# A change to a kernel

A Trainium2 kernel in raw Bass. Each change is traced through the code before it is run; then its result is given, and at the end why.

## The inputs

From the reference program:

~~~python
kernel_name = 'mk_gnn_resnorm_d4_gnn_r32_a80f78'
~~~

The reference program's inputs, by name, type and shape:

~~~text
x: float32 [3125, 128]
src: int32 [100000]
dst: int32 [100000]
edge_attr_64: float32 [100000, 64]
edge_weight: float32 [100000]
node_type_100: int32 [3125]
L0_gnn_Ws: float32 [5, 128, 128]
L0_gnn_bs: float32 [5, 128]
L1_gnn_W1: float32 [128, 128]
L1_gnn_as1: float32 [4, 32]
L1_gnn_ad1: float32 [4, 32]
L1_gnn_b1: float32 [128]
L1_gnn_W2: float32 [128, 128]
L1_gnn_as2: float32 [4, 32]
L1_gnn_ad2: float32 [4, 32]
L1_gnn_b2: float32 [128]
L1_gnn_W3: float32 [128, 128]
L1_gnn_as3: float32 [1, 128]
L1_gnn_ad3: float32 [1, 128]
L1_gnn_b3: float32 [128]
L2_gnn_emb: float32 [100, 128]
L2_gnn_Wd: float32 [64, 128]
L2_gnn_bd: float32 [128]
L2_gnn_Wc: float32 [256, 128]
L2_gnn_bc: float32 [128]
L3_gnn_W1: float32 [128, 128]
L3_gnn_b1: float32 [128]
L3_gnn_W2: float32 [128, 128]
L3_gnn_b2: float32 [128]
~~~

## The kernel

This version passes the check below. Parts that the changes do not touch are left out, as marked.

~~~python
from contextlib import ExitStack
import numpy as np
import concourse.bass as bass
from concourse import mybir
P = 128
N, E, D = 3125, 100000, 128
NB = -(-N // P)
NP_ = NB * P
T = 784
EP = P * T
SLOTS = 4
CT = 14
CT0 = 7
NRBF, NTYPE = 64, 100
SKIP = 1 << 20
BIG = 3.0e38
GB = 3
NG = -(-NB // GB)
NL0 = 5
GE = 4
NGRP = EP // (GE * P)
NITEM = NGRP + NB - 1
IPP = T // CT - 1
NSLOT = (NL0 - 1) * IPP
NBANK = -(-NB // 4)
assert NITEM <= NSLOT and T % CT == 0
CSCALE = 2.0 ** 40
GSZ, SSZ = 1904, 1904
PASSES = [dict(kind="first", H=0, RW=2 * D, W=D, CT=CT0)]
PASSES += [dict(kind="max", H=0, RW=D, W=D, CT=CT) for _ in range(NL0 - 1)]
PASSES += [dict(kind="gat", H=h, RW=D + 2 * h, W=D + 2 * h, CT=CT) for h in (4, 4)]
NPASS = len(PASSES)
# ... lines 33 to 37 left out
CF = 8
NDENSE = 11
DENSE_OF_PASS = [0, 1, 2, 3, 4, 5, 6]
GAT3 = 7
POST = [range(0, 4), range(4, 7), range(7, NG)]
WIDTH = [D] * 5 + [D + 8, D + 8, D + 2] + [D] * 3
def program(nc, A, out):
    fp32, i32, i16, bf16 = mybir.dt.float32, mybir.dt.int32, mybir.dt.int16, mybir.dt.bfloat16
    ALU, ACT, AX = mybir.AluOpType, mybir.ActivationFunctionType, mybir.AxisListType
    ctx = ExitStack()
    with ctx:
        def sb(name, shape, dt=fp32):
            return ctx.enter_context(nc.sbuf_tensor(name, shape, dt))
        def sem(name):
            return ctx.enter_context(nc.semaphore(name))
        def dram(name, shape):
            return nc.dram_tensor(name, shape, fp32, kind="Internal").ap()
# ... lines 55 to 64 left out
        G = [G_all[:, b * GSZ:(b + 1) * GSZ] for b in range(SLOTS)]
        S_all = sb("S_all", [P, SLOTS * SSZ])
        S = [S_all[:, b * SSZ:(b + 1) * SSZ] for b in range(SLOTS)]
        X = sb("X", [P, NB, D])
        XRES = sb("XRES", [P, NB, D])
        R = sb("R", [P, NB * (D + 8)])
        Hx = sb("Hx", [P, NB * (D + 8)])
        dst_i = Hx[:, 0:T].bitcast(i32)
        xT = sb("xT", [P, NP_])
        aggT = sb("aggT", [P, NP_])
        AGG = S_all[:, 0:NB * D].rearrange("p (b d) -> p b d", d=D)
        ad_e = sb("ad_e", [P, 4, NP_ // 4])
        ident = sb("ident", [P, P])
        shift = sb("shift", [P, P])
        wrap = sb("wrap", [P, P])
        WR = sb("WR", [P, NDENSE + 1, D + 8])
        bias = sb("bias", [P, NDENSE, D])
# ... lines 82 to 112 left out
        nodes = sb("nodes", [P, 16, NB])
# ... lines 114 to 117 left out
        V = sb("V", [P, P + 1])
# ... lines 119 to 121 left out
        DD = sb("DD", [4, 2, P])
        EE = sb("EE", [4, 2, P])
        prevm = sb("prevm", [4, P])
        denT = sb("denT", [4, P])
        FX = sb("FX", [P, D + 8])
# ... lines 127 to 141 left out
        PS = ctx.enter_context(nc.psum_tensor("PS", [P, 8, 512], fp32))
        (N_CNT, N_END, N_START, N_DEG, N_HAS, N_DINV, N_P, N_T0, N_T1, N_FREE, N_HI, N_BLK) = range(12)
        (N_POS, N_MAX, N_ROW1, N_ROW2, N_NEG, N_SELF, N_INV, N_E1) = (N_CNT, N_END, N_START, N_P, N_T0, N_T1, N_FREE, N_HI)
        def nd(i):
            return nodes[:, i, :]
        setup_in = sem("setup_in")
        ready_const = sem("ready_const")
        chain_v = sem("chain_v")
# ... lines 150 to 158 left out
        p_ready = sem("p_ready")
        cnt_ready = sem("cnt_ready")
        start_ps = sem("start_ps")
        nodes_ready = sem("nodes_ready")
        fix_ready = sem("fix_ready")
        deg_ready = sem("deg_ready")
        dinv_root = sem("dinv_root")
# ... lines 166 to 174 left out
        xT_ps = sem("xT_ps")
        xT_sb = sem("xT_sb")
        h_ps = sem("h_ps")
        h_sb = sem("h_sb")
# ... lines 179 to 214 left out
        item_idx = sem("item_idx")
# ... lines 216 to 220 left out
        hi_ps = sem("hi_ps")
# ... lines 222 to 255 left out
        out_stored = sem("out_stored")
        def rows(buf, w):
            return buf[:, 0:NB * w].rearrange("p (b w) -> p b w", w=w)
        def node_rows(ap):
            return ap.rearrange("(b p) w -> p b w", p=P)
        def blocks(g):
            return range(GB * g, min(NB, GB * g + GB))
        def span(g):
            return slice(blocks(g)[0], blocks(g)[-1] + 1)
        def src_of(d):
            return XRES if d in (0, 5, 8, 9) else X
        def g_rows(b, ps):
            return G[b][:, 0:ps["CT"] * ps["RW"]].rearrange("p (t w) -> p t w", w=ps["RW"])
        def s_rows(b, ps):
            return S[b][:, 0:ps["CT"] * ps["W"]].rearrange("p (t w) -> p t w", w=ps["W"])
        def s_cf(b):
            return S[b][:, CT0 * D:2 * CT0 * D].rearrange("p (t w) -> p t w", w=D)
        def ps_rows(bank, g, w):
            return PS[:, bank, 0:w * len(blocks(g))].rearrange("p (b w) -> p b w", w=w)
        def psum_row():
            return PS[:, 0:7, :].rearrange("p k c -> p (k c)")[:, 0:NP_]
        def kind_max(ps):
            return ps["kind"] == "max"
        def tail_bank(ps):
            return NBANK if kind_max(ps) else 6
        def adj_slot(q):
            def slot(r):
                return (r - NB) % 2 if NB <= r < 2 * NB else (r % SLOTS if r < NB else (r - 2 * NB) % SLOTS)
            return slot(q), sum(slot(r) == slot(q) for r in range(q + 1))
        def adj_tile(q):
            slot = adj_slot(q)[0]
            return (G_all, S_all)[slot // 2][:, (slot % 2) * NP_:(slot % 2 + 1) * NP_]
        def adj_wait(eng, q):
            slot, n = adj_slot(q)
            eng.wait_ge(adj_in[slot], 16 * n)
        block = ctx.enter_context(nc.Block())
        N_SETUP = 0
        @block.sync
        def _(sp):
            nonlocal N_SETUP
            def load(dst, src):
                nonlocal N_SETUP
                N_SETUP += 1
                sp.dma_start(dst, src).then_inc(setup_in, 16)
# ... lines 300 to 323 left out
            def load_ea(c, b):
                sp.dma_start(ea[b][:, :], ea_view[:, bass.ds(c * CT0 * NRBF, CT0 * NRBF)]).then_inc(ea_in[b], 16)
# ... lines 326 to 332 left out
            for k, ps in enumerate(PASSES):
                ct, w, H, base = ps["CT"], ps["W"], ps["H"], ps["slot_base"]
                d = DENSE_OF_PASS[k]
                for g in range(NG):
                    sp.wait_ge(h_sb, NG * d + g + 1)
                    sp.dma_start(node_rows(table[ps["RW"]])[:, span(g), 0:WIDTH[d]], rows(Hx, WIDTH[d])[:, span(g), :]).then_inc(table_stored, 16)
                if H:
                    j = k - 5
# ... lines 341 to 344 left out
                def store_block(item):
                    blk = sp.value_load(item_blk[0:1, bass.ds(item, 1)], min_val=0, max_val=NB - 1)
                    ends = sp.value_load(item_last[0:1, bass.ds(item, 1)], min_val=0, max_val=1)
                    sp.wait_ge(item_added, NBANK * item + NBANK)
                    sp.dma_start(adj.rearrange("(b p) d -> p b d", p=P)[:, :, bass.ds(blk * P, P)],
                                 counts.rearrange("p (b d) -> p b d", d=P), cond=ends).then_inc(item_stored, 16)
                def store(i, last=False):
                    for b in range(SLOTS):
                        c = i * SLOTS + b
# ... lines 354 to 387 left out
            for g in range(NG):
# ... lines 389 to 391 left out
                if full:
                    sp.dma_start(out[a:a + full * P, :].rearrange("(b p) d -> p b d", p=P), X[:, blocks(g)[0]:blocks(g)[0] + full, :]).then_inc(out_stored, 16)
                    n_out += 1
                if n % P:
                    sp.dma_start(out[a + full * P:a + n, :], X[0:n % P, blocks(g)[0] + full, :]).then_inc(out_stored, 16)
                    n_out += 1
            sp.wait_ge(out_stored, 16 * n_out)
        @block.gpsimd
        def _(gp):
            count = 0
            def link(ins):
                nonlocal count
                count += 1
                ins.then_inc(chain_g, 1)
                gp.wait_ge(chain_g, count)
            link(nc.gpsimd.memset(ident[:, :], 0.0))
            link(nc.gpsimd.memset(shift[:, :], 0.0))
# ... lines 409 to 414 left out
            C = D // 4
# ... lines 416 to 421 left out
            link(nc.gpsimd.affine_select(out=head_rows[:, :], in_=head_rows[:, :], compare_op=ALU.is_ge, fill=0.0,
                                         base=C - 1, pattern=[[-1, P]], channel_multiplier=C))
            link(nc.gpsimd.iota(small[:, 0:1], pattern=[[0, 1]], base=0, channel_multiplier=T, allow_small_or_imprecise_dtypes=True))
            link(nc.gpsimd.iota(nd(N_BLK), pattern=[[1, NB]], base=0, channel_multiplier=0, allow_small_or_imprecise_dtypes=True))
            nc.gpsimd.iota(nval[:, :], pattern=[[P, NB]], base=0, channel_multiplier=1,
                           allow_small_or_imprecise_dtypes=True).then_inc(ready_const, 1)
            def gather(dst, src, ix, s):
                gp.indirect_dma_start(out=dst, out_offset=None, in_=src,
                                      in_offset=bass.IndirectOffsetOnAxis(ap=ix, axis=0)).then_inc(s, 16)
            gp.wait_ge(setup_in, 16 * N_SETUP)
            for b in range(NB):
                gather(AGG[:, b, :], A["L2_gnn_emb"], ztype[:, b:b + 1], emb_rows)
            gp.wait_ge(p_ready, 1)
            for b in range(NB):
                if b >= SLOTS:
                    gp.wait_ge(ends_used, b - SLOTS + 1)
                gather(G[b % SLOTS][:, 0:T].bitcast(i32), A["dst"].rearrange("(p t) -> p t", t=T),
                       nodes_i[:, 2, b:b + 1], ends_rows[b % SLOTS])
            gp.wait_ge(ends_used, NB)
            gp.wait_ge(nodes_ready, 1)
            for k, ps in enumerate(PASSES):
                ct, w, H, base, rw = ps["CT"], ps["W"], ps["H"], ps["slot_base"], ps["RW"]
                if k == 0:
                    gp.wait_ge(emb_stored, 16)
                if H:
                    gp.wait_ge(zero_stored, 16)
                    hv = rows(Hx, rw)
                    for b in range(NB):
                        if b % GB == 0:
                            gp.wait_ge(h_sb, NG * DENSE_OF_PASS[k] + b // GB + 1)
                        gp.indirect_dma_start(out=starts_ad[H], out_offset=bass.IndirectOffsetOnAxis(ap=nodes_i[:, 1, b:b + 1], axis=0),
                                              in_=hv[:, b, D + H:D + 2 * H], in_offset=None,
                                              bounds_check=EP - 1, oob_is_err=False).then_inc(ad_scattered, 16)
                gp.wait_ge(table_stored, 16 * NG * (k + 1))
                if H:
                    gather(ad0[:, 0:rw], table[rw], edge_i[:, 2:3], ad_first)
                def gathers(i, first=False):
                    for b in range(SLOTS):
                        gr = g_rows(b, ps)
                        if not (first and k == 0):
                            gp.wait_ge(chunk_done[b], base + i)
                        gp.wait_ge(idx_staged[b], base + i + 1)
                        gp.sem_inc(go, 1)
                        for t in range(ct):
                            gather(gr[:, t, :], table[rw], idx[b][:, t:t + 1], gathered[b])
                gathers(0, first=True)
                with gp.Fori(1, ps["ITER"]) as i:
                    gathers(i)
                seams = [(runs[w], FX)] + ([(runs_cf, FX2)] if ps["kind"] == "first" else [])
                n0 = k + (1 if k else 0)
                for b in range(SLOTS):
                    stored = 16 * (base + ps["ITER"] + PASSES[0]["ITER"])
                    gp.wait_ge(run_stored[b], stored)
                for r, fx in seams:
                    gather(fx[:, 0:w], r, edge_i[:, 0:1], fix_in)
                gp.wait_ge(fix_new, k + 1)
                for r, fx in seams:
                    gp.indirect_dma_start(out=r, out_offset=bass.IndirectOffsetOnAxis(ap=edge_i[:, 1:2], axis=0),
                                          in_=fx[:, 0:w], in_offset=None,
                                          bounds_check=EP - 1, oob_is_err=False).then_inc(fix_out, 16)
                gp.wait_ge(fix_out, 16 * (n0 + len(seams)))
                rv = rows(R, w)
                for b in range(NB):
                    gather(rv[:, b, :], runs[w], nodes_i[:, 0, b:b + 1], end_in[b // GB])
                if k == 0:
                    for b in range(NB):
                        gather(AGG[:, b, :], runs_cf, nodes_i[:, 0, b:b + 1], cf_in)
                    gp.wait_ge(item_idx, 1)
                    for q, name in enumerate(("src", "dst")):
                        edges = A[name].rearrange("(g e) -> g e", e=GE * P)
                        for half, m in ((0, P), (1, NSLOT - P)):
                            gather(rows_a[2 * q + half][0:m, :].bitcast(i32), edges, edge_i[0:m, 3 + half:4 + half], item_rows)
                    nc.gpsimd.iota(iota_n, pattern=[[1, NP_]], base=0, channel_multiplier=0).then_inc(iota_ready, 1)
            gp.wait_ge(min_ready, 1)
            nc.gpsimd.memset(den_sum, 0.0).then_inc(den_clear, 1)
            gp.wait_ge(den_clear, 1)
            for m in range(NB):
                gp.wait_ge(pair_w, m + 1)
                if m:
                    gp.wait_ge(pair_den, m)
                nc.gpsimd.tensor_tensor(den_sum, den_sum, soft_w[m % 3], ALU.add).then_inc(pair_den, 1)
        @block.scalar
        def _(act):
            act.wait_ge(setup_in, 16 * N_SETUP)
            act.wait_ge(cos_arg, 1)
            nc.scalar.activation(gate[:, :], gate[:, :], ACT.Sin).then_inc(cos_done, 1)
            n_w = 0
            def weight(dst, src):
                nonlocal n_w
                n_w += 1
                act.wait_ge(w_ps, n_w)
                nc.scalar.copy(dst, src).then_inc(w_sb, 1)
            for l in range(NL0):
                weight(WR[:, l, 0:D], PS[:, 4, 0:D])
            for j, h in enumerate((4, 4, 1)):
                weight(wT[:, :], PS[:, 4, 0:D])
                weight(WR[:, 5 + j, D:D + 2 * h], PS[:, 4, 0:2 * h])
            act.wait_ge(deg_ready, 1)
            nc.scalar.activation(nd(N_T0), nd(N_T0), ACT.Sqrt).then_inc(dinv_root, 1)
            def transposed(dst, ps_sem, sb_sem, g, n0):
                m = P * len(blocks(g))
                act.wait_ge(ps_sem, n0 + g + 1)
                if g == 0 and sb_sem is xT_sb and n0:
                    act.wait_ge(h_ps, n0)
                nc.scalar.copy(dst[:, GB * P * g:GB * P * g + m], PS[:, g % 2, 0:m]).then_inc(sb_sem, 1)
            n_tail = n_fix = n_ln = 0
            def norms(d=None):
                nonlocal n_ln
                for g in range(NG + 1):
                    if g < NG:
                        act.wait_ge(ln_var, n_ln + g + 1)
                        nc.scalar.activation(mv[:, span(g), 1], mv[:, span(g), 1], ACT.Sqrt).then_inc(ln_std, 1)
                    if g and d is not None:
                        transposed(xT, xT_ps, xT_sb, g - 1, NG * d)
                n_ln += NG
            def layer_function(f, k, g):
                act.wait_ge(agg_ready, NG * (k if k < NL0 - 1 else k - 1) + g + 1)
                nc.scalar.activation(X[:, span(g), :], X[:, span(g), :], f).then_inc(x_ready, 1)
                transposed(xT, xT_ps, xT_sb, g, NG * (k + 1))
            def stage(ct, i, b):
                nc.scalar.copy(idx[b][:, 0:ct], src_i[:, bass.ds((i * SLOTS + b) * ct, ct)]).then_inc(idx_staged[b], 1)
            for b in range(SLOTS):
                stage(CT0, 0, b)
            for g in range(NG):
                transposed(xT, xT_ps, xT_sb, g, 0)
            for k, ps in enumerate(PASSES):
                ct, H, base, kind = ps["CT"], ps["H"], ps["slot_base"], ps["kind"]
                gbase = ps["gath_base"]
                def chunk_work(i):
                    for b in range(SLOTS):
                        c = i * SLOTS + b
                        if kind == "first":
                            act.wait_ge(ea_ps, c + 1)
                            if not (isinstance(i, int) and c < 2):
                                act.wait_ge(filt_ps, c - 1)
                            for hf, m in ((0, 4), (1, 3)):
                                ins = nc.scalar.copy(eaT[0:NRBF, b % 2, hf * 512:hf * 512 + m * P], PS[0:NRBF, hf, 0:m * P])
                            ins.then_inc(ea_sb, 1)
                        if kind == "gat":
                            act.wait_ge(soft_arg, (k - 5) * SLOTS * ps["ITER"] + c + 1)
                            nc.scalar.activation(pc[:, :, :, 0:H], dc[:, :, :, 0:H], ACT.Exp).then_inc(soft_exp, 1)
                        act.wait_ge(gathered[b], gbase + 16 * ct * (i + 1))
                        stage(ct, i + 1, b)
                chunk_work(0)
# ... lines 566 to 569 left out
                for b in range(SLOTS):
                    c = i * SLOTS + b
                    if kind == "first":
                        act.wait_ge(ea_ps, c + 1)
                        act.wait_ge(filt_ps, c - 1)
                        for hf, m in ((0, 4), (1, 3)):
                            ins = nc.scalar.copy(eaT[0:NRBF, b % 2, hf * 512:hf * 512 + m * P], PS[0:NRBF, hf, 0:m * P])
                        ins.then_inc(ea_sb, 1)
                    if kind == "gat":
                        act.wait_ge(soft_arg, (k - 5) * SLOTS * ps["ITER"] + c + 1)
                        nc.scalar.activation(pc[:, :, :, 0:H], dc[:, :, :, 0:H], ACT.Exp).then_inc(soft_exp, 1)
                    act.wait_ge(gathered[b], gbase + 16 * ct * (i + 1))
                    if k + 1 < NPASS:
                        stage(PASSES[k + 1]["CT"], 0, b)
                if kind == "gat":
                    n_tail += 1
                    act.wait_ge(tail_arg, n_tail)
                    nc.scalar.activation(EE[0:H, :, :], DD[0:H, :, :], ACT.Exp).then_inc(tail_exp, 1)
                    n_fix += 1
                    act.wait_ge(fix_arg, n_fix)
                    nc.scalar.activation(fxe[:, :, 0:H], fxm[:, 0:2, 0:H], ACT.Exp).then_inc(fix_exp, 1)
                    for q, groups in enumerate(POST):
                        act.wait_ge(post_arg, len(POST) * (k - 5) + q + 1)
                        cs = slice(span(groups[0]).start * H, span(groups[-1]).stop * H)
                        nc.scalar.activation(na[:, 4:6, cs], na[:, 2:4, cs], ACT.Exp).then_inc(post_exp, 1)
# ... lines 595 to 604 left out
            for j in range(2):
                act.wait_ge(rows_ps, j + 1)
                nc.scalar.copy(dst_row[j], psum_row()).then_inc(rows_sb, 1)
            act.wait_ge(rows_sb, 2)
            hx = rows(Hx, WIDTH[GAT3])
            for m in range(NB):
                if m >= 2:
                    act.wait_ge(pair_max, m - 1)
                if m >= 3:
                    act.wait_ge(pair_mm, m - 2)
                    act.wait_ge(pair_den, m - 2)
                nc.scalar.activation(pos_exp[m % 2], dst_row[0], ACT.Exp, bias=hx[:, m, D:D + 1])
                nc.scalar.activation(soft_w[m % 3], dst_row[1], ACT.Exp, bias=nodes[:, N_NEG, m:m + 1]).then_inc(pair_exp, 1)
            act.wait_ge(pair_mm, NB)
            act.wait_ge(pair_max, NB)
            nc.scalar.copy(xT[:, :], psum_row()).then_inc(acc_sb, 1)
            act.wait_ge(self_arg, 1)
            nc.scalar.activation(nd(N_SELF), nd(N_SELF), ACT.Exp).then_inc(self_exp, 1)
            norms()
# ... lines 624 to 626 left out
            for r in range(2):
                act.wait_ge(gcn_ps, r + 1)
                nc.scalar.copy(xT[:, :], psum_row()).then_inc(gcn_sb, 1)
                if r == 0:
                    for g in range(NG):
# ... lines 632 to 634 left out
        def _(pe):
            pe.wait_ge(ready_const, 1)
            pe.wait_ge(part_ready, 1)
            nc.tensor.matmul(PS[:, 5, 0:P], small[:, 1:2].to_broadcast([P, P]), ident[:, :], start=True, stop=True)
            nc.tensor.matmul(PS[:, 5, P:P + 1], shift[:, :], small[:, 1:2], start=True, stop=True).then_inc(part_rows, 1)
            pe.wait_ge(flag_ready, 1)
            nc.tensor.matmul(PS[:, 5, 2 * P:3 * P], small[:, 8:9].to_broadcast([P, P]), ident[:, :], start=True, stop=True).then_inc(flag_rows, 1)
            pe.wait_ge(setup_in, 16 * N_SETUP)
            n_w = 0
            def weight(ins):
                nonlocal n_w
                n_w += 1
                ins.then_inc(w_ps, 1)
                pe.wait_ge(w_sb, n_w)
            for l in range(NL0):
                weight(nc.tensor.transpose(PS[:, 4, 0:D], w_raw[:, l, :], ident[:, :]))
            pe.wait_ge(att_ready, 1)
            for j, h in enumerate((4, 4, 1)):
                weight(nc.tensor.transpose(PS[:, 4, 0:D], WR[:, 5 + j, 0:D], ident[:, :]))
                weight(nc.tensor.matmul(PS[:, 4, 0:2 * h], wT[:, :], att_m[:, j, 0:2 * h], start=True, stop=True))
            pe.wait_ge(cnt_ready, 1)
            nc.tensor.matmul(PS[:, 6, 0:NB], shift[:, :], nd(N_CNT), start=True, stop=False)
            nc.tensor.matmul(PS[:, 6, 0:NB], wrap[:, :], nd(N_T1), start=False, stop=True).then_inc(start_ps, 1)
            nc.tensor.matmul(PS[:, 5, 0:NB], ident[:, P - 1:P].to_broadcast([P, P]), nd(N_CNT), start=True, stop=True).then_inc(hi_ps, 1)
            def dense(d):
                src, w = src_of(d), WIDTH[d]
                for g in range(NG):
                    if d:
                        pe.wait_ge(x_ready, NG * (d - 1) + g + 1)
                    if g >= 2:
                        pe.wait_ge(xT_sb, NG * d + g - 1)
                    for n, b in enumerate(blocks(g)):
                        ins = nc.tensor.transpose(PS[:, g % 2, n * P:(n + 1) * P], src[:, b, :], ident[:, :])
                    ins.then_inc(xT_ps, 1)
                    if g:
                        product(d, g - 1)
                product(d, NG - 1)
            def product(d, g):
                w = WIDTH[d]
                pe.wait_ge(xT_sb, NG * d + g + 1)
                if NG * d + g >= 2:
                    pe.wait_ge(h_sb, NG * d + g - 1)
                for n, b in enumerate(blocks(g)):
                    o = PS[:, 2 + (NG * d + g) % 2, n * w:(n + 1) * w]
                    ins = nc.tensor.matmul(o, xT[:, b * P:(b + 1) * P], WR[:, d, 0:w], start=True, stop=(d != CF))
                    if d == CF:
                        ins = nc.tensor.matmul(o, aggT[:, b * P:(b + 1) * P], WR[:, NDENSE, 0:w], start=False, stop=True)
                ins.then_inc(h_ps, 1)
            for k, ps in enumerate(PASSES):
                H, kind, w = ps["H"], ps["kind"], ps["W"]
                dense(DENSE_OF_PASS[k])
                if k == 1:
                    pe.wait_ge(cf_ready, 1)
                    for g in range(NG):
                        if g >= 2:
                            pe.wait_ge(aggT_sb, g - 1)
                        for n, b in enumerate(blocks(g)):
                            ins = nc.tensor.transpose(PS[:, g % 2, n * P:(n + 1) * P], AGG[:, b, :], ident[:, :])
                        ins.then_inc(aggT_ps, 1)
                    pe.wait_ge(aggT_sb, NG)
                    pe.wait_ge(h_sb, 2 * NG)
                    pe.wait_ge(item_f, 1)
                    for q in range(2):
                        for t in range(GE):
                            for half, m in ((0, P), (1, NSLOT - P)):
                                ins = nc.tensor.transpose(PS[:, GE * q + t, half * P:half * P + m],
                                                          rows_a[2 * q + half][0:m, t * P:(t + 1) * P], ident[0:m, 0:m])
                    ins.then_inc(item_ps, 1)
                    pe.wait_ge(item_tab, 1)
                if kind_max(ps):
                    def items(i, first=False, n=SLOTS):
                        for b in range(n):
                            item = (k - 1) * IPP + i * SLOTS + b
                            def counts_of(t, j):
                                for m in range(4 * j, min(NB, 4 * j + 4)):
                                    ins = nc.tensor.matmul(PS[:, j, m % 4 * P:(m % 4 + 1) * P],
                                                           src_hot[t][:, m * P:(m + 1) * P], dst_hot[:, t, :],
                                                           start=(t == 0 and m % 4 == 0), stop=(t == GE - 1 and (m % 4 == 3 or m == NB - 1)),
                                                           skip_group_check=True)
                                return ins
                            for t in range(2):
                                pe.wait_ge(hot_ready, item * GE + t + 1)
                                for j in range(NBANK):
                                    if t == 0 and not (k == 1 and first and b == 0):
                                        pe.wait_ge(item_added, NBANK * item - NBANK + j + 1)
                                    counts_of(t, j)
                            pe.wait_ge(hot_ready, item * GE + GE)
                            for j in range(NBANK):
                                for t in range(2, GE):
                                    ins = counts_of(t, j)
                                ins.then_inc(item_sum, 1)
                    if k > 1:
                        pe.wait_ge(h_sb, NG * (k + 1))
                    items(0, first=True)
                    with pe.Fori(1, ps["ITER"] - 1) as i:
                        items(i)
                    items(ps["ITER"] - 1, n=SLOTS - 1)
                if kind == "first":
                    pe.wait_ge(h_sb, NG)
                    def filters(i, first=False):
                        for b in range(SLOTS):
                            c = i * SLOTS + b
                            pe.wait_ge(ea_in[b], 16 * (i + 1))
                            if not (first and b == 0):
                                pe.wait_ge(ea_sb, c)
                            pe.sem_inc(go, 1)
                            for t in range(CT0):
                                ins = nc.tensor.transpose(PS[0:NRBF, t // 4, (t % 4) * P:(t % 4 + 1) * P],
                                                          ea[b][:, t * NRBF:(t + 1) * NRBF], ident[:, :])
                            ins.then_inc(ea_ps, 1)
                            pe.wait_ge(ea_sb, c + 1)
                            if not (first and b < 2):
                                pe.wait_ge(filt_used, c - 1)
                            for t in range(CT0):
                                ins = nc.tensor.matmul(PS[:, 2 + 2 * (b % 2) + t // 4, (t % 4) * P:(t % 4 + 1) * P],
                                                       eaT[:, b % 2, t * P:(t + 1) * P], wd[:, :], start=True, stop=True)
                            ins.then_inc(filt_ps, 1)
                    filters(0, first=True)
                    with pe.Fori(1, ps["ITER"]) as i:
                        filters(i)
# ... lines 755 to 763 left out
                if H:
                    pe.wait_ge(tail_exp, k - 4)
                    hr = head_rows[0:4, :] if H == 4 else ones_row[0:1, :]
                    nc.tensor.matmul(PS[:, 7, 0:P], hr, EE[0:H, 0, :], start=True, stop=True)
                    nc.tensor.matmul(PS[:, 7, P:2 * P], hr, EE[0:H, 1, :], start=True, stop=True).then_inc(tail_B, 1)
                pe.wait_ge(tail_V, k + 1)
                ins = nc.tensor.transpose(PS[:, tail_bank(ps), 0:P], V[:, 0:P], ident[:, :])
# ... lines 771 to 779 left out
            pe.wait_ge(min_ready, 1)
            nc.tensor.transpose(PS[0:1, 7, 0:P], small[:, 20:21], ident[:, :]).then_inc(min_T, 1)
            pe.wait_ge(min_one, 1)
            nc.tensor.matmul(PS[:, 7, P:P + 1], ones_row[0:1, :], small[0:1, 21:22], start=True, stop=True).then_inc(min_ps, 1)
            pe.wait_ge(max_ready, 1)
            for g in range(NG):
# ... lines 786 to 820 left out
            for r in range(2):
                d = CF + 1 + r
                dense(d)
                pe.wait_ge(h_sb, NG * (d + 1))
                for m in range(NB):
                    q = (2 + r) * NB + m
# ... lines 827 to 843 left out
        def _(dve):
            vec = nc.vector
            count = 0
            def link(ins):
                nonlocal count
                count += 1
                ins.then_inc(chain_v, 1)
                dve.wait_ge(chain_v, count)
            def tt(o, a, b, op):
                return vec.tensor_tensor(o, a, b, op)
            def ts(o, a, s1, s2, op0, op1=None):
                return vec.tensor_scalar(o, a, s1, s2, op0, op1) if op1 is not None else vec.tensor_scalar(o, a, s1, None, op0)
# ... lines 856 to 883 left out
            link(ts(nd(N_P), nd(N_P), float(P - 1), None, ALU.min))
            vec.tensor_copy(nodes_i[:, 2, :], nd(N_P)).then_inc(p_ready, 1)
            link(tt(small[:, 4:5], small[:, 2:3], small[:, 3:4], ALU.is_equal))
            link(tt(small[:, 5:6], small[:, 1:2], small[:, 2:3], ALU.is_equal))
# ... lines 888 to 902 left out
            for j, h in enumerate((4, 4, 1)):
                for q in range(2):
                    o = att_m[:, j, q * h:(q + 1) * h]
                    if h == 4:
                        ins = ts(o, head_of[:, :], att[:, j, q:q + 1], None, ALU.mult)
                    else:
                        ins = vec.tensor_copy(o, att[:, j, q:q + 1])
            ins.then_inc(att_ready, 1)
# ... lines 911 to 915 left out
            link(tt(mask, mask, same, ALU.mult))
            link(ts(same.bitcast(i32), gate[:, :], 0.1, None, ALU.mult))
            link(ts(same, same.bitcast(i32), -10.0, None, ALU.mult))
            link(tt(gate[:, :], gate[:, :], same, ALU.add))
            link(ts(same, gate[:, :], -1.0, None, ALU.mult))
            link(tt(gate[:, :], gate[:, :], same, ALU.max))
            link(ts(same, gate[:, :], -1.0, 10.0, ALU.mult, ALU.add))
            link(tt(gate[:, :], gate[:, :], same, ALU.min))
            ts(gate[:, :], gate[:, :], -float(np.pi) / 5.0, float(np.pi) / 2.0, ALU.mult, ALU.add).then_inc(cos_arg, 1)
            dve.wait_ge(cos_done, 1)
            link(ts(gate[:, :], gate[:, :], 0.5, 0.5, ALU.mult, ALU.add))
            link(tt(gate[:, :], gate[:, :], mask, ALU.mult))
            for b in range(NB):
                dve.wait_ge(ends_rows[b % SLOTS], 16 * (b // SLOTS + 1))
                o = R[:, (b % 2) * T:(b % 2 + 1) * T]
                ts(o, G[b % SLOTS][:, 0:T].bitcast(i32), nval[:, b:b + 1], None, ALU.is_le).then_inc(ends_used, 1)
                dve.wait_ge(ends_used, b + 1)
                link(vec.tensor_reduce(nodes[:, N_CNT, b:b + 1], o, AX.X, ALU.add))
            link(ts(nd(N_T0), nd(N_P), float(T), None, ALU.mult))
            link(tt(nd(N_CNT), nd(N_CNT), nd(N_T0), ALU.add))
            link(vec.memset(nodes[:, N_T1, 0:1], 0.0))
            vec.tensor_copy(nodes[:, N_T1, 1:NB], nodes[:, N_CNT, 0:NB - 1]).then_inc(cnt_ready, 1)
            dve.wait_ge(start_ps, 1)
            dve.wait_ge(cnt_ready, 1)
            link(vec.tensor_copy(nd(N_START), PS[:, 6, 0:NB]))
            link(tt(nd(N_DEG), nd(N_CNT), nd(N_START), ALU.subtract))
            link(ts(nd(N_HAS), nd(N_DEG), 1.0, None, ALU.min))
            link(ts(nd(N_END), nd(N_CNT), -1.0, 0.0, ALU.add, ALU.max))
            link(vec.tensor_copy(nodes_i[:, 0, :], nd(N_END)))
            link(ts(nd(N_T1), nd(N_HAS), -float(SKIP), float(SKIP), ALU.mult, ALU.add))
            link(tt(nd(N_T1), nd(N_T1), nd(N_START), ALU.add))
            vec.tensor_copy(nodes_i[:, 1, :], nd(N_T1)).then_inc(nodes_ready, 1)
            ts(nd(N_T0), nd(N_DEG), 1.0, None, ALU.add).then_inc(deg_ready, 1)
            dve.wait_ge(dinv_root, 1)
            link(vec.reciprocal(nd(N_DINV), nd(N_T0)))
            def item_list():
# ... lines 952 to 963 left out
                link(ts(cv, cv, float(NGRP - 1), None, ALU.min))
                vec.tensor_copy(edge_i[:, 3:5], cv).then_inc(item_idx, 1)
            def floor_of(o, a, scale, ti, tf):
                link(ts(tf, a, scale, None, ALU.mult))
                link(vec.tensor_copy(ti, tf))
                link(vec.tensor_copy(o, ti))
                link(tt(tf, o, tf, ALU.is_gt))
                link(tt(o, o, tf, ALU.subtract))
            def nval_blk():
                return nodes[:, N_BLK, :]
            def staircase():
# ... lines 975 to 995 left out
                if NSLOT > NITEM:
                    link(vec.memset(item_src[:, :, NITEM:NSLOT], -1.0))
                tt(item_dst, PS[:, GE:2 * GE, 0:NSLOT], cb.unsqueeze(1).to_broadcast([P, GE, NSLOT]), ALU.add).then_inc(item_tab, 1)
                dve.wait_ge(item_tab, 1)
            dve.wait_ge(hi_ps, 1)
            item_list()
            has = nd(N_HAS).unsqueeze(2).to_broadcast([P, NB, D])
            n_ln = 0
            def layer_norm(src, dst, done, before=None, d=None):
                nonlocal n_ln
                for g in range(NG + 2):
                    if g < NG:
                        if before:
                            before(g)
                        bs = span(g)
                        for b in blocks(g):
                            ins = vec.bn_stats(stats[:, b, :], src[:, b, :])
                        link(ins)
                        for b in blocks(g):
                            ins = vec.bn_aggr(mv[:, b, :], stats[:, b, :])
                        link(ins)
                        ts(mv[:, bs, 1], mv[:, bs, 1], 1e-5, None, ALU.add).then_inc(ln_var, 1)
                        link(tt(src[:, bs, :], src[:, bs, :], mv[:, bs, 0:1].to_broadcast([P, len(blocks(g)), D]), ALU.subtract))
                    if 1 <= g <= NG:
                        bs, n = span(g - 1), len(blocks(g - 1))
                        dve.wait_ge(ln_std, n_ln + g)
                        link(vec.reciprocal(stats[:, bs, 0], mv[:, bs, 1]))
                        tt(dst[:, bs, :], src[:, bs, :], stats[:, bs, 0:1].to_broadcast([P, n, D]), ALU.mult).then_inc(done, 1)
                    if g >= 2 and d is not None:
                        dense_out(d, g - 2)
                n_ln += NG
            def dense_out(d, g):
                hx = rows(Hx, WIDTH[d])
                bs = blocks(g)
                dve.wait_ge(h_ps, NG * d + g + 1)
                p = ps_rows(2 + (NG * d + g) % 2, g, WIDTH[d])
                o = hx[:, span(g), :]
                if d in (5, 6, 7):
                    ins = vec.tensor_copy(o, p)
                elif d >= 9:
                    ins = tt(o, p, nodes[:, N_DINV, span(g)].unsqueeze(2).to_broadcast([P, len(bs), D]), ALU.mult)
                else:
                    ins = tt(o, p, bias[:, d:d + 1, :].to_broadcast([P, len(bs), D]), ALU.add)
                ins.then_inc(h_sb, 1)
            for g in range(NG):
                dense_out(0, g)
            for k, ps in enumerate(PASSES):
                kind, ct, w, H, rw, base = ps["kind"], ps["CT"], ps["W"], ps["H"], ps["RW"], ps["slot_base"]
                it = ps["ITER"]
                d = DENSE_OF_PASS[k]
                if k == 1:
                    dve.wait_ge(cf_in, 16 * NB)
                    tt(AGG[:, :, :], AGG[:, :, :], has, ALU.mult).then_inc(cf_ready, 1)
                if k == 1:
                    dve.wait_ge(aggT_ps, NG)
                    staircase()
                if H:
                    if k == 5:
# ... lines 1054 to 1064 left out
                def one_hot(item, t):
                    ts(dst_hot[:, t, :], iota_n[:, 0:P], item_dst[:, t, bass.ds(item, 1)], CSCALE, ALU.is_equal, ALU.mult)
                    ts(src_hot[t], iota_n, item_src[:, t, bass.ds(item, 1)], None, ALU.is_equal).then_inc(hot_ready, 1)
                def add_bank(item, j):
                    n = min(512, NP_ - 512 * j)
                    own = counts[:, 512 * j:512 * j + n]
                    vec.scalar_tensor_tensor(own, own, item_keep[:, bass.ds(item, 1)], PS[:, j, 0:n], ALU.mult, ALU.add).then_inc(item_added, 1)
                def chunk(i, b, first, last=False):
# ... lines 1073 to 1075 left out
                    def step(ins):
                        nonlocal n
                        n += 1
                        ins.then_inc(chain_v, 1)
                        return n
                    def after(m):
                        dve.wait_ge(chain_v, c0 + m)
# ... lines 1083 to 1096 left out
                    def fold(o, p, kk, g, op0, op1):
                        return vec.scalar_tensor_tensor(o, p, kk, g, op0, op1)
                    def one(buf, t):
                        return buf[:, bass.ds(c * ct + t, 1)]
# ... lines 1101 to 1138 left out
                    else:
# ... lines 1140 to 1158 left out
                        C = D // H
# ... lines 1160 to 1234 left out
                def arrived(g):
                    dve.wait_ge(end_in[g], 16 * len(blocks(g)) * (k + 1))
                def has_of(g):
                    return has[:, span(g), :]
                if k < NL0 - 1:
                    for g in range(NG + 2):
                        if g < NG:
                            arrived(g)
                            tt(X[:, span(g), :], rv[:, span(g), :], has_of(g), ALU.mult).then_inc(agg_ready, 1)
                        if g >= 2:
                            dense_out(k + 1, g - 2)
                elif not H:
                    def residual(g):
                        arrived(g)
                        link(tt(X[:, span(g), :], rv[:, span(g), :], has_of(g), ALU.mult))
                        link(tt(X[:, span(g), :], X[:, span(g), :], XRES[:, span(g), :], ALU.add))
                    layer_norm(X, XRES, x_ready, residual, k + 1)
                else:
                    hx = rows(Hx, rw)
                    v3 = lambda q, bs=slice(0, NB): na[:, q, bs.start * H:bs.stop * H].rearrange("p (b h) -> p b h", h=H)
                    C = D // H
# ... lines 1256 to 1260 left out
                    for q, groups in enumerate(POST):
# ... lines 1262 to 1270 left out
                        tt(v(3), v(1), v(0), ALU.subtract).then_inc(post_arg, 1)
                        dve.wait_ge(post_exp, len(POST) * (k - 5) + q + 1)
                        link(tt(v(4), v(4), hs, ALU.mult))
                        link(tt(v(7), rv[:, bs, D:D + H], v(4), ALU.mult))
                        link(tt(v(7), v(7), v(5), ALU.add))
                        link(ts(v(7), v(7), 1e-16, None, ALU.add))
                        link(vec.reciprocal(v(7), v(7)))
                        link(tt(v(4), v(4), v(7), ALU.mult))
                        link(tt(v(5), v(5), v(7), ALU.mult))
                        for g in groups:
                            gs, n = span(g), len(blocks(g))
                            bc = lambda q: v3(q, gs).unsqueeze(3).to_broadcast([P, n, H, C])
                            tt(v4d(X[:, gs, :]), v4d(rv[:, gs, 0:D]), bc(4), ALU.mult)
                            link(tt(v4d(tmpg[:, 0:n, :]), v4d(hx[:, gs, 0:D]), bc(5), ALU.mult))
                            link(tt(X[:, gs, :], X[:, gs, :], tmpg[:, 0:n, :], ALU.add))
                            tt(X[:, gs, :], X[:, gs, :], bias[:, k:k + 1, :].to_broadcast([P, n, D]), ALU.add).then_inc(agg_ready, 1)
                            if g:
                                dense_out(k + 1, g - 1)
                    dense_out(k + 1, NG - 1)
            dve.wait_ge(h_sb, NG * (GAT3 + 1))
            hx = rows(Hx, WIDTH[GAT3])
            a_s, a_d = hx[:, :, D], hx[:, :, D + 1]
            vec.tensor_reduce(small[:, 20:21], a_s, AX.X, ALU.min).then_inc(min_ready, 1)
            dve.wait_ge(min_T, 1)
            vec.tensor_reduce(small[0:1, 21:22], PS[0:1, 7, 0:P], AX.X, ALU.min).then_inc(min_one, 1)
            link(vec.memset(big_max, 0.0))
            dve.wait_ge(min_ps, 1)
            link(ts(small[:, 22:23], PS[:, 7, P:P + 1], -1.0, None, ALU.add))
            link(ts(nd(N_POS), a_s, small[:, 22:23], None, ALU.subtract))
            for m in range(NB):
                adj_wait(dve, m)
                vec.scalar_tensor_tensor(big_max, adj_tile(m), nodes[:, N_POS, m:m + 1], big_max, ALU.min, ALU.max).then_inc(adj_used, 1)
                dve.wait_ge(adj_used, m + 1)
            dve.sem_inc(max_ready, 1)
            for g in range(NG):
                bs = slice(blocks(g)[0], blocks(g)[-1] + 1)
                dve.wait_ge(max_T, g + 1)
                vec.tensor_reduce(nodes[:, N_MAX, bs], ps_rows(g % 2, g, D), AX.X, ALU.max).then_inc(max_used, 1)
            dve.wait_ge(max_used, NG)
            link(tt(nd(N_MAX), nd(N_MAX), nd(N_POS), ALU.max))
# ... lines 1311 to 1335 left out
            def attention_out(g):
                bs, nb = span(g), len(blocks(g))
                dve.wait_ge(acc_T, g + 1)
                link(tt(X[:, bs, :], ps_rows(g % 2, g, D), nodes[:, N_INV, bs].unsqueeze(2).to_broadcast([P, nb, D]), ALU.mult))
                dve.sem_inc(acc_used, 1)
                link(tt(X[:, bs, :], X[:, bs, :], own[:, bs, :], ALU.add))
                link(tt(X[:, bs, :], X[:, bs, :], bias[:, GAT3:GAT3 + 1, :].to_broadcast([P, nb, D]), ALU.add))
                link(tt(X[:, bs, :], X[:, bs, :], XRES[:, bs, :], ALU.add))
            layer_norm(X, XRES, x_ready, attention_out)
            for g in range(NG):
                dense_out(CF, g)
            dve.wait_ge(h_sb, NG * (CF + 1))
            def gated_out(g):
                link(tt(X[:, span(g), :], rows(Hx, D)[:, span(g), :], XRES[:, span(g), :], ALU.add))
            layer_norm(X, XRES, x_ready, gated_out, CF + 1)
            def gcn_sum(r, g):
                d, bs, nb = CF + 1 + r, span(g), len(blocks(g))
                dve.wait_ge(gcn_T, r * NG + g + 1)
                link(vec.scalar_tensor_tensor(X[:, bs, :], ps_rows(g % 2, g, D), 1.0 / CSCALE, rows(Hx, D)[:, bs, :], ALU.mult, ALU.add))
                link(tt(X[:, bs, :], X[:, bs, :], nodes[:, N_DINV, bs].unsqueeze(2).to_broadcast([P, nb, D]), ALU.mult))
                tt(X[:, bs, :], X[:, bs, :], bias[:, d:d + 1, :].to_broadcast([P, nb, D]), ALU.add).then_inc(gcn_out, 1)
            for g in range(NG):
                gcn_sum(0, g)
# ... lines 1359 to 1362 left out
            def last_out(g):
                gcn_sum(1, g)
                dve.wait_ge(gcn_out, NG + g + 1)
                link(tt(XRES[:, span(g), :], X[:, span(g), :], XRES[:, span(g), :], ALU.add))
            layer_norm(XRES, X, out_ready, last_out)
def kernel(**inputs):
    import concourse.bacc as bacc
    from concourse.bass_utils import run_bass_kernel_spmd
    def padded(a, n, fill=0):
        a = np.asarray(a)
        return np.concatenate([a, np.full((n - a.shape[0],) + a.shape[1:], fill, a.dtype)])
# ... lines 1374 to 1379 left out
    for name, a in arrays.items():
        feed[f"in_{name}"] = np.ascontiguousarray(a)
        aps[name] = nc.dram_tensor(f"in_{name}", a.shape, mybir.dt.from_np(a.dtype), kind="ExternalInput").ap()
    out = nc.dram_tensor("out_nodes", (N, D), mybir.dt.float32, kind="ExternalOutput").ap()
# ... lines 1384 to 1387 left out
~~~

## The check

Each version is built for the chip and then run in the instruction-level simulator with its race detector on. The run must end, and the outputs must be finite and agree with the reference within bounds. A version can fail by a data race, a semaphore race, a deadlock, NaN or inf, wrong values, a read of memory that it has not written, or a refusal by the build. The simulator fills memory that was never written with NaN and refuses most reads of bytes that still belong to an earlier tile.

## Change 1, to the kernel above

~~~diff
--- before.py
+++ after.py
@@ -438,7 +438,6 @@
                 gather(G[b % SLOTS][:, 0:T].bitcast(i32), A["dst"].rearrange("(p t) -> p t", t=T),
                        nodes_i[:, 2, b:b + 1], ends_rows[b % SLOTS])
             gp.wait_ge(ends_used, NB)
-            gp.wait_ge(nodes_ready, 1)
             for k, ps in enumerate(PASSES):
                 ct, w, H, base, rw = ps["CT"], ps["W"], ps["H"], ps["slot_base"], ps["RW"]
                 if k == 0:
@@ -467,6 +466,8 @@
                 gathers(0, first=True)
                 with gp.Fori(1, ps["ITER"]) as i:
                     gathers(i)
+                if k == 0:
+                    gp.wait_ge(nodes_ready, 1)
                 seams = [(runs[w], FX)] + ([(runs_cf, FX2)] if ps["kind"] == "first" else [])
                 n0 = k + (1 if k else 0)
                 for b in range(SLOTS):
@@ -516,14 +517,17 @@
             for j, h in enumerate((4, 4, 1)):
                 weight(wT[:, :], PS[:, 4, 0:D])
                 weight(WR[:, 5 + j, D:D + 2 * h], PS[:, 4, 0:2 * h])
-            act.wait_ge(deg_ready, 1)
-            nc.scalar.activation(nd(N_T0), nd(N_T0), ACT.Sqrt).then_inc(dinv_root, 1)
             def transposed(dst, ps_sem, sb_sem, g, n0):
                 m = P * len(blocks(g))
                 act.wait_ge(ps_sem, n0 + g + 1)
                 if g == 0 and sb_sem is xT_sb and n0:
                     act.wait_ge(h_ps, n0)
                 nc.scalar.copy(dst[:, GB * P * g:GB * P * g + m], PS[:, g % 2, 0:m]).then_inc(sb_sem, 1)
+            act.wait_ge(p_ready, 1)
+            for g in range(NG):
+                transposed(xT, xT_ps, xT_sb, g, 0)
+            act.wait_ge(deg_ready, 1)
+            nc.scalar.activation(nd(N_T0), nd(N_T0), ACT.Sqrt).then_inc(dinv_root, 1)
             n_tail = n_fix = n_ln = 0
             def norms(d=None):
                 nonlocal n_ln
@@ -542,8 +546,6 @@
                 nc.scalar.copy(idx[b][:, 0:ct], src_i[:, bass.ds((i * SLOTS + b) * ct, ct)]).then_inc(idx_staged[b], 1)
             for b in range(SLOTS):
                 stage(CT0, 0, b)
-            for g in range(NG):
-                transposed(xT, xT_ps, xT_sb, g, 0)
             for k, ps in enumerate(PASSES):
                 ct, H, base, kind = ps["CT"], ps["H"], ps["slot_base"], ps["kind"]
                 gbase = ps["gath_base"]
@@ -652,10 +654,6 @@
             for j, h in enumerate((4, 4, 1)):
                 weight(nc.tensor.transpose(PS[:, 4, 0:D], WR[:, 5 + j, 0:D], ident[:, :]))
                 weight(nc.tensor.matmul(PS[:, 4, 0:2 * h], wT[:, :], att_m[:, j, 0:2 * h], start=True, stop=True))
-            pe.wait_ge(cnt_ready, 1)
-            nc.tensor.matmul(PS[:, 6, 0:NB], shift[:, :], nd(N_CNT), start=True, stop=False)
-            nc.tensor.matmul(PS[:, 6, 0:NB], wrap[:, :], nd(N_T1), start=False, stop=True).then_inc(start_ps, 1)
-            nc.tensor.matmul(PS[:, 5, 0:NB], ident[:, P - 1:P].to_broadcast([P, P]), nd(N_CNT), start=True, stop=True).then_inc(hi_ps, 1)
             def dense(d):
                 src, w = src_of(d), WIDTH[d]
                 for g in range(NG):
@@ -680,9 +678,15 @@
                     if d == CF:
                         ins = nc.tensor.matmul(o, aggT[:, b * P:(b + 1) * P], WR[:, NDENSE, 0:w], start=False, stop=True)
                 ins.then_inc(h_ps, 1)
+            dense(0)
+            pe.wait_ge(cnt_ready, 1)
+            nc.tensor.matmul(PS[:, 6, 0:NB], shift[:, :], nd(N_CNT), start=True, stop=False)
+            nc.tensor.matmul(PS[:, 6, 0:NB], wrap[:, :], nd(N_T1), start=False, stop=True).then_inc(start_ps, 1)
+            nc.tensor.matmul(PS[:, 5, 0:NB], ident[:, P - 1:P].to_broadcast([P, P]), nd(N_CNT), start=True, stop=True).then_inc(hi_ps, 1)
             for k, ps in enumerate(PASSES):
                 H, kind, w = ps["H"], ps["kind"], ps["W"]
-                dense(DENSE_OF_PASS[k])
+                if k:
+                    dense(DENSE_OF_PASS[k])
                 if k == 1:
                     pe.wait_ge(cf_ready, 1)
                     for g in range(NG):
@@ -731,6 +735,7 @@
                     items(ps["ITER"] - 1, n=SLOTS - 1)
                 if kind == "first":
                     pe.wait_ge(h_sb, NG)
+                    pe.wait_ge(item_idx, 1)
                     def filters(i, first=False):
                         for b in range(SLOTS):
                             c = i * SLOTS + b
@@ -925,6 +930,21 @@
             dve.wait_ge(cos_done, 1)
             link(ts(gate[:, :], gate[:, :], 0.5, 0.5, ALU.mult, ALU.add))
             link(tt(gate[:, :], gate[:, :], mask, ALU.mult))
+            def dense_out(d, g):
+                hx = rows(Hx, WIDTH[d])
+                bs = blocks(g)
+                dve.wait_ge(h_ps, NG * d + g + 1)
+                p = ps_rows(2 + (NG * d + g) % 2, g, WIDTH[d])
+                o = hx[:, span(g), :]
+                if d in (5, 6, 7):
+                    ins = vec.tensor_copy(o, p)
+                elif d >= 9:
+                    ins = tt(o, p, nodes[:, N_DINV, span(g)].unsqueeze(2).to_broadcast([P, len(bs), D]), ALU.mult)
+                else:
+                    ins = tt(o, p, bias[:, d:d + 1, :].to_broadcast([P, len(bs), D]), ALU.add)
+                ins.then_inc(h_sb, 1)
+            for g in range(NG):
+                dense_out(0, g)
             for b in range(NB):
                 dve.wait_ge(ends_rows[b % SLOTS], 16 * (b // SLOTS + 1))
                 o = R[:, (b % 2) * T:(b % 2 + 1) * T]
@@ -1024,21 +1044,6 @@
                     if g >= 2 and d is not None:
                         dense_out(d, g - 2)
                 n_ln += NG
-            def dense_out(d, g):
-                hx = rows(Hx, WIDTH[d])
-                bs = blocks(g)
-                dve.wait_ge(h_ps, NG * d + g + 1)
-                p = ps_rows(2 + (NG * d + g) % 2, g, WIDTH[d])
-                o = hx[:, span(g), :]
-                if d in (5, 6, 7):
-                    ins = vec.tensor_copy(o, p)
-                elif d >= 9:
-                    ins = tt(o, p, nodes[:, N_DINV, span(g)].unsqueeze(2).to_broadcast([P, len(bs), D]), ALU.mult)
-                else:
-                    ins = tt(o, p, bias[:, d:d + 1, :].to_broadcast([P, len(bs), D]), ALU.add)
-                ins.then_inc(h_sb, 1)
-            for g in range(NG):
-                dense_out(0, g)
             for k, ps in enumerate(PASSES):
                 kind, ct, w, H, rw, base = ps["kind"], ps["CT"], ps["W"], ps["H"], ps["RW"], ps["slot_base"]
                 it = ps["ITER"]
@@ -1284,9 +1289,10 @@
                             link(tt(v4d(tmpg[:, 0:n, :]), v4d(hx[:, gs, 0:D]), bc(5), ALU.mult))
                             link(tt(X[:, gs, :], X[:, gs, :], tmpg[:, 0:n, :], ALU.add))
                             tt(X[:, gs, :], X[:, gs, :], bias[:, k:k + 1, :].to_broadcast([P, n, D]), ALU.add).then_inc(agg_ready, 1)
-                            if g:
-                                dense_out(k + 1, g - 1)
-                    dense_out(k + 1, NG - 1)
+                            if g >= 2:
+                                dense_out(k + 1, g - 2)
+                    for g in (NG - 2, NG - 1):
+                        dense_out(k + 1, g)
             dve.wait_ge(h_sb, NG * (GAT3 + 1))
             hx = rows(Hx, WIDTH[GAT3])
             a_s, a_d = hx[:, :, D], hx[:, :, D + 1]
~~~

### Trace

1. The hunks, in order.
   - Pool: `gp.wait_ge(nodes_ready, 1)` moves from before the passes to after pass 0's `gathers`. Touches `G`, `idx`, `nodes_i`, `edge_i`.
   - Scalar: the nine `transposed(xT, ..., 0)` move up behind a new wait on `p_ready`. The `deg_ready` wait and Sqrt follow them, and `stage(CT0, 0, b)` comes later still. Touches `xT`, banks 0 and 1, `xT_ps`, `xT_sb`.
   - Tensor: `dense(0)` moves before the `cnt_ready` wait and its three matmuls (banks 6, 6, 5); the loop skips it at k = 0.
   - Tensor: new `pe.wait_ge(item_idx, 1)` before `filters`.
   - Vector: `dense_out` and its nine calls for d = 0 move before the ends loop. Touches `Hx`, banks 2 and 3, `h_ps`, `h_sb`.
   - Vector: in GAT passes `dense_out` trails by two groups instead of one.

2. Does the new start-up order form a cycle? NB = 25, NG = 9. Vector reaches `dense_out(0, 0)` after `att_ready`, `p_ready`, `cos_arg` and the `cos_done` wait. Scalar does Sin on `cos_arg`, then the weights, which PE feeds after `att_ready`. All of these precede the wait on `h_ps`. PE transposes g = 0 and g = 1 into banks 0 and 1, then `product(0, 0)` waits `xT_sb` >= 1. Scalar supplies it after `p_ready`. `product(0, 2)` waits `h_sb` >= 1, supplied by `dense_out(0, 0)`; `product(0, 8)` waits `h_sb` >= 7, supplied by g = 6. Transpose g = 8 waits `xT_sb` >= 7. Every need points backwards, so this stage ends.

3. Next stage: Vector runs the ends loop, fed by Pool, which needs only `p_ready` and `ends_used`. `cnt_ready` then frees PE, which by then has finished `dense(0)`. `start_ps` returns to Vector, `deg_ready` frees Scalar, which is past its ninth copy, and `dinv_root` returns. `hi_ps` was issued already. `item_list` raises `item_idx`, and PE's new wait passes. No printed step there needs a filter or a gather, so no cycle is visible.

4. Banks. `dense(0)` writes 0 to 3; the weight phase used 4, drained by `w_sb`. Earlier uses of bank 5 are `part_rows` and `flag_rows`; `hi_ps` writes bank 5 only after `cnt_ready`, as before. The filters write `2 + 2 * (b % 2) + t // 4`, so banks 2, 3, 4, 5, and transposes 0 and 1. Can filters hit bank 5 while Vector still reads `hi_ps` results? The old guard was `h_sb` >= 9, which followed `item_list`. It now comes too early. The new `item_idx` wait replaces it: the increment is on the last instruction of `item_list`, `vec.tensor_copy(edge_i[:, 3:5], cv)`, behind a linked chain. The full body is not printed, but a read of bank 5 must be inside it before that end. Banks 2 and 3 stay under `h_sb` >= 9, and banks 0 and 1 under `xT_sb` >= 9, taken by the last product.

5. Bank 6 holds `start_ps`; Vector copies it under `link`, and the tail transposes come far later, the first behind `chunk_done`. The Trainium skill's PSUM page makes two engines on one bank and quadrant an error; no such pair is unordered here.

6. `Hx` aliases `dst_i = Hx[:, 0:T]`. `dense_out(0, g)` now overwrites columns 0 to 3199 before the ends loop. Who reads `dst_i` between the new and old places? The ends loop reads `G[...]`, gathered from DRAM `A["dst"]`, and `nval`. The node arithmetic reads `nodes`. `item_list` is partly left out; its printed end handles `cv`. Pool, Scalar and PE show no read of `dst_i`. No printed line reads it late. Earlier Vector reads are ahead of the `cos_done` wait or linked.

7. `bias[:, 0]` is read earlier than before; it comes from setup, and no printed line between the two places writes it. `XRES`, the source for d = 0, is read by PE after `setup_in` at its full count, in both versions.

8. `xT` is written earlier. The old guard was `deg_ready`, behind all gate work; the new guards are `p_ready` plus the Sin's `cos_arg`. Could Vector still use `xT` as scratch? After `p_ready` the printed uses are `small`, `att_m`, `gate`, `mask`, `same`, `R` and `nodes`. After `cos_arg`, `mask` is left as an unprinted view, in `tt(gate, gate, mask)`. Its definition is left out. If it lay in `xT` this would race; no printed line places it there. The added `p_ready` wait fits scratch use before that point. This stays the main open point.

9. Pool gathers without `nodes_ready`. `gather(gr[:, t, :], ...)` writes G slots of 7 * 256 = 1792 columns. The ends loop's reads of G are done at `ends_used` >= 25, which is still waited. Between there and `nodes_ready` Vector touches `R` and `nodes` only. The index tiles come from `idx_staged`, raised by Scalar's copies after `deg_ready`; the table comes by `table_stored` >= 144 with NG = 9 at k = 0. `nodes_i[:, 0, b]` is first read at the `end_in` gathers and `nodes_i[:, 1, b]` at k = 5, both after the moved wait. Program order on the Pool queue places the wait before those DMAs are issued.

10. Vector's `chunk` is after `item_list` as before, so early gathers fill four slots and then stop at `chunk_done[b]`. The first `chunk_done` need does not feed anything Vector waits on earlier. Closed.

11. Early `h_sb` lets SP store `Hx` rows to the table sooner. `Hx` is next written at d = 1, after pass 0's gathers have run on `table_stored`. Its data are final once `h_sb` counts 9.

12. GAT delay. For g = 0..8, `dense_out(k + 1, g - 2)` covers 0 to 6 and the tail covers NG - 2 = 7 and 8. Deadlock? `dense_out` of g - 2 needs product g - 2, issued after transpose g - 1, whose `x_ready` comes from `agg_ready` of g - 1, already raised. `product` 8 waits the `h_sb` of group 6, written in the loop. Order is increasing, so the counts match.

13. Overwrite in place: at k = 6 rows shrink from 136 to 130. Writing group 6 fills columns 2340 to 2729 while remaining reads of `hx` are at or past group 8, column 3264; group 7 and 8 writes come after all reads. At k = 5 widths are both 136. Writing later only moves writes away from reads.

14. Names: `dense_out` uses `rows`, `bias`, `ts`/`tt`, `nodes`, all defined above its new place; it is still in scope for `layer_norm`. Operands are unchanged.

15. Weighing: no cycle, lost count or unguarded bank appears. The riskiest new access is Scalar's early write of `xT`, closed by `act.wait_ge(p_ready, 1)` as far as the printed lines reach; next is the filters' bank 5, closed by `pe.wait_ge(item_idx, 1)`. The forecast is a pass, with the unprinted home of `mask` as the remaining risk of a data race.

Verdict before the run: it passes the check (chance of passing: 80 in 100).

### Result

The version passed the check.

## Why change 1 passed

A near version failed with a data race:

~~~text
PsumBankConflict: PSUM bank conflict (core 0): PE WRITE(PS) and the earlier DVE READ(PS) both use PSUM bank 5, partitions 0-31, and nothing orders them: the earlier instruction is DVE instruction #134 and engine PE is only synchronized with DVE instructions through #132.
Prior Instruction I-15027 : DVE TensorCopy wait:S[hi_ps]>=1 out=[dt.float32@nodes_set+175:[[400, 128], [1, 25]]] in=[dt.float32@PS_set+2560:[[4096, 128], [1, 25]]]  update:S[chain_v]++1
[cut]
~~~

From that version to this one:

~~~diff
--- before.py
+++ after.py
@@ -736,4 +736,5 @@
                 if kind == "first":
                     pe.wait_ge(h_sb, NG)
+                    pe.wait_ge(item_idx, 1)
                     def filters(i, first=False):
                         for b in range(SLOTS):
~~~

The change calls `dense_out(0, g)` before the ends loop, so `h_sb` reaches NG = 9 before `item_list()`. In the first kernel those calls stood after `item_list()`, so `pe.wait_ge(h_sb, NG)` also showed PE that Vector had finished its bank 5 read. Odd chunks of `filters` write banks `2 + 2 * (b % 2) + t // 4`, that is 4 and 5, and with `first and b < 2` no `filt_used` wait covers chunk 1.

The near version had only the `h_sb` wait. Its message names a Vector TensorCopy that waits `hi_ps` and reads PS+2560, which is 5 * 512, bank 5, against a PE write. The PE instruction is cut; it is likely the chunk 1 filter matmul. PE was synchronized through #132, likely the `deg_ready` increment reached through Scalar's `ea_sb`; the copy is #134, after the reciprocal.

`pe.wait_ge(item_idx, 1)` closes it: that increment sits on the last instruction of `item_list`, which Vector issues after the copy and its linked chain. The deciding rule, from the message and the Trainium skill's PSUM page, is that two engines may not use one bank and quadrant unordered. The rest of that chain is not printed. The version's pass is a simulator result; no run on a chip is shown.

The trace in hindsight. The forecast was right, and step 4 decided it: it saw that `h_sb` "now comes too early" and that `item_idx` replaces it.

Step 2 is false in "the weights, which PE feeds after `att_ready`": the first five `w_raw` transposes precede that wait. Step 9 is false in "Vector touches `R` and `nodes` only": it also writes `nodes_i` and reads bank 6. Step 13 is false in "Writing group 6 fills columns 2340 to 2729 while remaining reads of `hx` are at or past group 8": that call follows group 8's read in the trip g = 8, so no loop read remains.

Step 3 is too wide in "No printed step there needs a filter or a gather": the ends loop waits `ends_rows`, which Pool's gathers raise, so it holds only for the pass gathers. Step 8's list of printed uses after `p_ready` leaves out `head_of`, `att`, `Hx`, `bias`, `G`, `nval`, `nodes_i` and banks 2, 3 and 6, none of which is `xT`. Step 14 is false in "`ts`/`tt`": `dense_out` calls `tt` and `vec.tensor_copy`, not `ts`.

Steps 4, 6, 8 and 10 rested on left-out lines. The pass settles step 8's doubt about `mask` for the simulator.

To carry over. When a producer is moved earlier, list what its semaphore ordered besides its own data: a wait such as `h_sb` may also have guarded a PSUM bank that another engine still reads, and then needs a replacement.
